# A change to a kernel

A Trainium2 kernel in raw Bass. Each change is traced through the code before it is run; then its result is given, and at the end why.

## The inputs

From the reference program:

~~~python
kernel_name = 'mk_conv_seq_d2_conv_nchw128_r2_251faa'
~~~

The reference program's inputs, by name, type and shape:

~~~text
x: float32 [8, 64, 64, 64]
L0_conv_k_td: float32 [9, 64, 64]
L0_conv_k_dt: float32 [9, 64, 64]
L0_conv_k_lr: float32 [9, 64, 64]
L0_conv_k_rl: float32 [9, 64, 64]
L1_conv_w_fc1: float32 [16, 64]
L1_conv_ln1_w: float32 [16]
L1_conv_ln1_b: float32 [16]
L1_conv_w_fc2: float32 [1600, 16]
L1_conv_ln2_w: float32 [64]
L1_conv_ln2_b: float32 [64]
L1_conv_w_expand: float32 [256, 64]
L1_conv_w_shrink: float32 [64, 256]
L1_conv_grn_gamma: float32 [256]
L1_conv_grn_beta: float32 [256]
~~~

## The kernel

This version passes the check below. Parts that the changes do not touch are left out, as marked.

~~~python
import math
from contextlib import ExitStack
import concourse.bass as bass
from concourse import mybir
F32 = mybir.dt.float32
F32R = mybir.dt.float32r
BF16 = mybir.dt.bfloat16
ALU = mybir.AluOpType
ACT = mybir.ActivationFunctionType
AX = mybir.AxisListType
P = 128
B, C, H, W = 8, 64, 64, 64
TAPS = 9
REACH = 2
OFFSETS = 2 * REACH + 1
WP, HP = W // 2, H // 2
PADDED = WP + 2 * REACH
LINE = B * WP
UNROLL = 12
ROWS_A_LOAD = 4
# ... lines 21 to 26 left out
CR, CE = C // 4, 4 * C
HALVES = CE // P
# ... lines 29 to 31 left out
UNITS = 2 * B
ROWS = HP // 2
UCOLS = ROWS * W
CROWS = ROWS // 2
COLS = CROWS * W
SUBS = 2
STAT_COLS = UCOLS // 4 // SUBS
XW, XJ = W + K - 1, HP + 2
PE_TAPS = [(1, s) for s in range(K)]
DVE_TAPS = [("cross", 0), ("cross", 1), ("cross", 3), ("cross", 4), ("up", 0), ("up", 4), ("down", 0), ("down", 4),
# ... lines 42 to 44 left out
ACT_TAPS = [MIDDLE + SIDES, MIDDLE[::-1] + SIDES]
def build(nc, x, k_td, k_dt, k_lr, k_rl, fc1, ln1_w, ln1_b, fc2, ln2_w, ln2_b,
          expand, shrink, gamma, beta, out):
    with ExitStack() as ctx:
        ctx.enter_context(nc.allow_non_contiguous_dma(reason="small parameters and rows of images"))
        psum = ctx.enter_context(nc.psum_tensor("psum", [P, 8, 512], F32))
        bank = [psum[:, i, :] for i in range(8)]
        def sb(name, shape, dt=F32):
            return ctx.enter_context(nc.sbuf_tensor(name, shape, dt))
        kept = dict(
            x=sb("x", [P, B, HP, W]),
            ident=sb("ident", [P, P]),
            ident_half=sb("ident_half", [P, C]),
            centre=sb("centre", [P, 2, C]),
# ... lines 59 to 65 left out
            expand_t=sb("expand_t", [P, HALVES, P]),
            shrink_t=sb("shrink_t", [P, HALVES, C]),
            ln2=sb("ln2", [P, 2]),
            gamma=sb("gamma", [P, HALVES]),
            beta=sb("beta", [P, HALVES]),
# ... lines 71 to 74 left out
def scans(nc, bank, kept, x, kernels, fc1, ln1_w, ln1_b, fc2, ln2_w, ln2_b,
          expand, shrink, gamma, beta):
    ident = kept["ident"]
# ... lines 78 to 80 left out
    with ExitStack() as ctx:
        def sb(name, shape, dt=F32):
            return ctx.enter_context(nc.sbuf_tensor(name, shape, dt))
# ... lines 84 to 97 left out
        ln2 = kept["ln2"]
# ... lines 99 to 123 left out
        def line(s, r):
            image = by_w if s < 2 else by_h
# ... lines 126 to 147 left out
        def _(sp):
# ... lines 149 to 174 left out
            for h in range(2):
                sp.dma_start(fc2_in[C * h:C * h + C, :],
                             fc2.rearrange("(c t) r -> c (t r)", t=K * K)).then_inc(params, 16)
                sp.dma_start(expand_in[:, :, h, :],
                             expand.rearrange("(m o) c -> o m c", m=HALVES)).then_inc(params, 16)
# ... lines 180 to 184 left out
            sp.dma_start(kept["gamma"][:, :], gamma.rearrange("(m o) -> o m", m=HALVES)).then_inc(params, 16)
            sp.dma_start(kept["beta"][:, :], beta.rearrange("(m o) -> o m", m=HALVES)).then_inc(params, 16)
            for i, v in enumerate((ln1_w, ln1_b)):
                sp.dma_start(kept["ln1_wb"][:, i, :],
                             v.rearrange("(a r) -> a r", a=1).to_broadcast([B, CR])).then_inc(params, 16)
# ... lines 190 to 193 left out
        def _(pool):
            pool.memset(ident[:, :], 0.0).then_inc(ident_zero, 1)
# ... lines 196 to 200 left out
            pool.memset(kept["centre"][:, :, :], 0.0).then_inc(consts, 1)
# ... lines 202 to 204 left out
            pool.affine_select(out=own, in_=own, compare_op=ALU.is_ge, fill=0.0, base=0,
                               pattern=[[-CR, T_GROUP]], channel_multiplier=1).then_inc(mask_step, 1)
            pool.wait_ge(mask_step, 2)
            pool.affine_select(out=own, in_=own, compare_op=ALU.is_ge, fill=0.0, base=CR - 1,
                               pattern=[[CR, T_GROUP]], channel_multiplier=-1).then_inc(mask_step, 1)
# ... lines 210 to 216 left out
            def add_line(n, last_line):
                pool.wait_ge(line_done, n)
                pool.wait_ge(summed, n - first[3])
                pool.tensor_tensor(line_sum, line_sum, last_line, ALU.add).then_inc(summed, 1)
# ... lines 221 to 228 left out
            pool.tensor_copy(line_sum, line(3, W - 1)).then_inc(summed, 1)
# ... lines 230 to 232 left out
        def _(act):
            def spread(i, n, part):
                g, p, v = part // 2, part % 2, n % STAGES
                load = STAGES * i + n
                rows = (by_w[:, :, ROWS_A_LOAD * load:ROWS_A_LOAD * (load + 1), :] if isinstance(i, int) else
# ... lines 238 to 245 left out
            def turn(r, j, hp, count):
                if count is not None:
                    act.wait_ge(line_done, count)
                for p in range(2):
# ... lines 250 to 254 left out
                    src = (by_w[C * p:C * p + C, :, r, :] if isinstance(r, int) else
                           by_w[C * p:C * p + C, :, bass.ds(r, 1), :].rearrange("c b a i -> c b (a i)"))
                    act.activation(dst, src, ACT.Copy).then_inc(turned, 1)
# ... lines 258 to 287 left out
            act.activation(kept["expand_t"][:, :, :],
                           prep_ps[0][:, 0:HALVES * P].rearrange("p (m o) -> p m o", m=HALVES), ACT.Copy)
            n = T_GROUPS - 1
            act.activation(kept["fc2_t"][:, 0:n, :], prep_ps[2][:, 0:n * P].rearrange("k (g c) -> k g c", c=P), ACT.Copy)
            act.activation(kept["fc2_t"][0:CR, n, :], prep_ps[2][0:CR, n * P:(n + 1) * P], ACT.Copy)
            act.wait_ge(line_done, first[3])
            act.activation(kept_line(3, W - 1), line(3, W - 1), ACT.Copy)
        @block.vector
        def _(dve):
# ... lines 297 to 303 left out
            def split_low(s):
                dve.tensor_tensor(taps_lo[:, s, :, :], taps[:, s, :, :, :].rearrange("p d o c -> p d (o c)"),
                                  taps_hi[:, s, :, :].bitcast(F32), ALU.subtract).then_inc(taps_ready, 1)
            def split_later(s):
                dve.wait_ge(later_high, s)
                split_low(s)
# ... lines 310 to 313 left out
            split_low(0)
            def prepare_constants():
                dve.wait_ge(consts, 1)
                dve.memset(kept["pick"][0:C, SUBS - 1:SUBS], 1.0 / C)
                dve.memset(kept["pick"][C:P, 2 * SUBS - 1:2 * SUBS], 1.0 / C)
                dve.wait_ge(ident_ready, 1)
                dve.tensor_tensor(kept["ident_half"][:, :], ident[:, 0:C], ident[:, C:P], ALU.add)
                dve.wait_ge(params, 16 * N_PARAMS)
                for hp in range(2):
                    half = slice(C * hp, C * hp + C)
                    dve.tensor_scalar(kept["centre"][half, hp, :], ident[half, half], 1.0 / C, ln2[half, 0:1],
                                      ALU.subtract, ALU.mult)
            part = slice(REACH, REACH + WP)
            as_lines = lambda t: t.rearrange("p (b i) -> p b i", b=B)
            def keep_line(s, k, slot):
                made = (slot + 1) % SLOTS
                dve.wait_ge(low_ready, first[s] + k + 1)
                dve.tensor_tensor(kept_line(s, row_of(s, k)), line_hi[:, made, :, part].bitcast(F32),
                                  line_lo[:, made, :, part].bitcast(F32), ALU.add).then_inc(line_done, 1)
            def high(s, k, slot):
# ... lines 334 to 339 left out
                dve.scalar_tensor_tensor(out=line_hi[:, (slot + 1) % SLOTS, :, part],
                                         in0=as_lines(line_ps[slot][:, 0:LINE]), scalar=0.0,
                                         in1=x_line, op0=ALU.max, op1=ALU.add).then_inc(high_ready, 1)
            def low(s, k, slot):
# ... lines 344 to 346 left out
                dve.scalar_tensor_tensor(out=line_lo[:, (slot + 1) % SLOTS, :, part],
                                         in0=as_lines(line_ps[slot][:, 0:LINE]), scalar=0.0,
                                         in1=as_lines(rest[:, slot % 2, :]), op0=ALU.max,
                                         op1=ALU.add).then_inc(low_ready, 1)
# ... lines 351 to 380 left out
        def _(pe):
            def main_product(s, k, slot):
# ... lines 383 to 385 left out
                for d in range(OFFSETS):
                    mm = pe.matmul(line_ps[slot][:, 0:LINE], taps_hi[:, s, d, :],
                                   line_hi[:, slot, :, d:d + WP], start=(d == 0), stop=(d == OFFSETS - 1))
                mm.then_inc(main_done, 1)
            def low_products(s, k, slot):
# ... lines 391 to 397 left out
                for d in range(OFFSETS):
                    mm = pe.matmul(line_ps[slot][:, 0:LINE], taps_hi[:, s, d, :],
                                   line_lo[:, slot, :, d:d + WP], start=False, stop=(d == OFFSETS - 1),
                                   skip_group_check=True)
                mm.then_inc(low_done, 1)
# ... lines 403 to 414 left out
            def prepare():
                pe.wait_ge(params, 16 * N_PARAMS)
                pe.wait_ge(ident_ready, 1)
                for m in range(HALVES):
                    pe.transpose(prep_ps[0][:, m * P:(m + 1) * P],
                                 expand_in[:, m, :, :].rearrange("o a c -> o (a c)"), ident[:, :])
                for m in range(HALVES):
                    pe.transpose(prep_ps[1][:, m * C:(m + 1) * C], shrink_in[:, m * P:(m + 1) * P], ident[0:C, 0:C])
                pe.transpose(prep_ps[1][:, HALVES * C:HALVES * C + CR], fc1_in[:, :, :].rearrange("r a c -> r (a c)"),
                             ident[0:CR, 0:CR])
                for g in range(T_GROUPS):
                    n = min(P, K * K * CR - g * P)
                    mm = pe.transpose(prep_ps[2][0:n, g * P:(g + 1) * P], fc2_in[:, g * P:g * P + n], ident[:, :])
                mm.then_inc(prep_mm, 1)
# ... lines 429 to 439 left out
def block_two(nc, psum, kept, out):
    x = kept["x"]
    conv_ps, exp_ps, out_ps, stat_ps = psum[:, 0:4, :], psum[:, 4:6, :], psum[:, 6, :], psum[:, 7, :]
    acc = conv_ps.rearrange("p (u c) (j w) -> p u (c j) w", u=2, w=W)
    with ExitStack() as ctx:
        def sb(name, shape, dt=F32):
            return ctx.enter_context(nc.sbuf_tensor(name, shape, dt))
        def sem(name):
            return ctx.enter_context(nc.semaphore(name))
        N_DVE, N_ACT = len(DVE_TAPS) + 1, len(ACT_TAPS[0])
        PART_STEPS = N_ACT - 1
        VAR_STEPS = 2
        WIDE = 3
        INNERS = 2
        EXP_SETS = 2
        LAST = UNITS - 1
        FREE_CONV = 4 * (LAST - 1)
        RESP_STEPS = 5
        x_hi = sb("x_hi", [P, 2, ROWS, XW], F32R)
        x_lo = sb("x_lo", [P, 2, ROWS, XW], F32R)
        dyn_hi = sb("dyn_hi", [P, 2, len(PE_TAPS), 2, C], F32R)
# ... lines 461 to 468 stand in the diff
        var = sb("var", [P, STAT_COLS])
        std = sb("std", [P, STAT_COLS])
        rstd = sb("rstd", [P, 2, STAT_COLS])
        rstd_wide = sb("rstd_wide", [P, UCOLS])
# ... lines 473 to 479 stand in the diff
        expand_bias = sb("expand_bias", [P, HALVES])
        out_bias = sb("out_bias", [P, 1])
        eps_col = sb("eps_col", [P, 1])
        pooled = sb("pooled", [P, B])
        hid = sb("hid", [B, 3, CR])
        hid_each = squares[0:B, 0:T_GROUP * CR].rearrange("b (t r) -> b t r", t=T_GROUP)
        hid_stat = sb("hid_stat", [B, 4])
        hid_own = squares[:, 256:256 + T_GROUP * B].rearrange("p (t b) -> p t b", t=T_GROUP)
# ... lines 488 to 492 left out
        rstd_dram = nc.dram_tensor("rstd_dram", [2, P, STAT_COLS], F32, kind="Internal").ap()
        pads = sem("pads")
        weights_mm = sem("weights_mm")
# ... lines 496 to 498 left out
        hid_var = sem("hid_var")
        hid_sd = sem("hid_sd")
# ... lines 501 to 510 left out
        conv_done = sem("conv_done")
        tap_step = sem("tap_step")
        prod_ready = sem("prod_ready")
        part_step = sem("part_step")
# ... lines 515 to 522 left out
        spread_made = sem("spread_made")
        wide_done = sem("wide_done")
        normed_ready = sem("normed_ready")
        exp_done = sem("exp_done")
        gelu_done = sem("gelu_done")
        energy_ready = sem("energy_ready")
        energy_summed = sem("energy_summed")
# ... lines 530 to 535 left out
        SLOTS_RUN = range(-1, UNITS)
        def place(u, kind, col):
            b, h = u // 2, u % 2
            dw = col - 2
            w0, w1 = max(0, -dw), min(W, W - dw)
            j0, j1 = ROWS * h, ROWS * (h + 1)
            if kind == "up":
                lo = max(j0, 1)
                return (x[:, b, lo - 1:j1 - 1, w0 + dw:w1 + dw], slice(lo - j0, ROWS), slice(w0, w1),
                        tap_all[:, col, b:b + 1])
            if kind == "down":
                hi = min(j1, HP - 1)
                return (x[:, b, j0 + 1:hi + 1, w0 + dw:w1 + dw], slice(0, hi - j0), slice(w0, w1),
                        tap_all[:, (K - 1) * K + col, b:b + 1])
            return crossed[:, h, :, w0 + dw:w1 + dw], slice(0, ROWS), slice(w0, w1), tap_cross[:, col, b:b + 1]
        def exp_set(e):
            first = 4 if e < FREE_CONV else (4, 0)[(e - FREE_CONV) % EXP_SETS]
            return psum[:, first:first + 2, :]
        def out_bank(k):
            if k < 2 * (LAST - 3):
                return out_ps
# ... lines 557 to 562 stand in the diff
        @block.sync
        def _(sp):
            o = out.rearrange("b c (j p) w -> b p c j w", p=2)
            def cross(u):
                b, h = u // 2, u % 2
                if u >= 2:
                    sp.wait_ge(tap_step, N_DVE * (u - 1))
                lo, hi = max(ROWS * h - 1, 0), min(ROWS * (h + 1) + 1, HP)
                sp.dma_start(crossed[0:C, h, ROWS - (ROWS * (h + 1) - 1 - lo):ROWS, :],
                             x[C:P, b, lo:ROWS * (h + 1) - 1, :]).then_inc(crossed_loaded[h], 16)
                sp.dma_start(crossed[C:P, h, 0:hi - ROWS * h - 1, :],
                             x[0:C, b, ROWS * h + 1:hi, :]).then_inc(crossed_loaded[h], 16)
            def store(u):
                b, j = u // 2, ROWS * (u % 2)
                sp.wait_ge(finished, 2 * (u + 1))
                for p in range(2):
                    sp.dma_start(o[b, p][:, j:j + ROWS, :], x[C * p:C * p + C, b, j:j + ROWS, :]).then_inc(stored, 16)
            def store_chunk(u, c):
                b, j = u // 2, ROWS * (u % 2) + CROWS * c
                sp.wait_ge(finished, 2 * u + c + 1)
                for p in range(2):
                    sp.dma_start(o[b, p][:, j:j + CROWS, :], x[C * p:C * p + C, b, j:j + CROWS, :]).then_inc(stored, 16)
            def spread_rstd(u):
# ... lines 586 to 592 left out
                rows = rstd_dram[u % 2].rearrange("(g q) n -> g (q n)", g=4)
                for h in range(2):
                    mine = rows[:, SUBS * h * STAT_COLS:SUBS * (h + 1) * STAT_COLS].rearrange("(a g) n -> a g n", a=1)
                    sp.dma_start(rstd_wide[C * h:C * h + C, :].rearrange("p (g n) -> p g n", g=4),
                                 mine.to_broadcast([C, 4, SUBS * STAT_COLS])).then_inc(rstd_spread, 16)
            cross(0)
            for s in SLOTS_RUN:
                if s - 1 in range(UNITS):
# ... lines 601 to 603 left out
                if s + 2 < UNITS:
# ... lines 605 to 607 left out
            for u in range(LAST - 1, UNITS):
                for c in range(2):
                    store_chunk(u, c)
            sp.wait_ge(stored, 32 * (UNITS + 2))
        @block.gpsimd
        def _(pool):
            for t in (x_hi, x_lo):
                for w in (0, W + 2):
                    pool.memset(t[:, :, :, w:w + 2].bitcast(F32), 0.0)
            pool.memset(eps_col[:, :], EPS).then_inc(pads, 1)
            def split_high(u):
                pool.wait_ge(conv_done, 2 * (u - 1))
                pool.tensor_copy(x_hi[:, u % 2, :, 2:2 + W],
                                 x[:, u // 2, ROWS * (u % 2):ROWS * (u % 2 + 1), :]).then_inc(xhi_ready, 1)
            def split_low(u):
                pool.wait_ge(xhi_ready, u + 1)
                pool.tensor_tensor(x_lo[:, u % 2, :, 2:2 + W], x[:, u // 2, ROWS * (u % 2):ROWS * (u % 2 + 1), :],
                                   x_hi[:, u % 2, :, 2:2 + W].bitcast(F32), ALU.subtract).then_inc(xlo_ready, 1)
            def add_part(u, rows, cols, other):
                dst = part[:, u % 2, rows, cols]
# ... lines 628 to 634 stand in the diff
            def make_dyn(b):
                shape = [P, 2 * len(PE_TAPS), C]
                diagonal = kept["ident_half"][:, :].rearrange("p (a c) -> p a c", a=1).to_broadcast(shape)
                if b >= 2:
                    pool.wait_ge(conv_done, 4 * (b - 1))
                for t, full in ((tap_hi, dyn_hi), (tap_lo, dyn_lo)):
                    t = t[:, b, :, :].bitcast(F32).rearrange("p t (o a) -> p (t o) a", a=1).to_broadcast(shape)
                    last = pool.tensor_tensor(full[:, b % 2, :, :, :].rearrange("p t o c -> p (t o) c"),
                                              diagonal, t, ALU.mult)
                last.then_inc(dyn_ready, 1)
            def norm(u):
                pool.wait_ge(rstd_spread, 32 * (u + 1))
                if u > 0:
                    pool.wait_ge(exp_done, 4 * u)
                image = inner[:, u % INNERS, :, :].rearrange("p j w -> p (j w)")
                pool.tensor_tensor(normed[:, :], image, rstd_wide[:, :], ALU.mult).then_inc(normed_ready, 1)
            pool.wait_ge(taps_known, 1)
            pool.wait_ge(dyn_ready, 1)
            def make_spread():
                pool.wait_ge(part_step, PART_STEPS * UNITS)
                for k in range(SUBS):
                    row = kept["ident"][:, :].rearrange("p (g h k a) -> p g h k a", g=4, k=SUBS, a=1)[:, :, 0:2, k, :]
                    pool.tensor_copy(spread[:, :, k, :].rearrange("p g (h c) -> p g h c", c=C),
                                     row.to_broadcast([P, 4, 2, C])).then_inc(spread_made, 1)
            for s in range(UNITS):
                e = s - 2
                if e >= 0:
                    norm(e)
                for n in range(1, N_ACT):
                    add_product(s, n)
                if s + 2 < UNITS:
                    split_high(s + 2)
                    split_low(s + 2)
# ... lines 668 to 672 left out
        def _(act):
            def split_high(u):
                act.activation(x_hi[:, u % 2, :, 2:2 + W], x[:, u // 2, ROWS * (u % 2):ROWS * (u % 2 + 1), :],
                               ACT.Copy).then_inc(xhi_ready, 1)
            def product(u, n):
                src, rows, cols, weight = place(u, *ACT_TAPS[u % 2][n])
                if n == 0:
                    if u > 1:
                        act.wait_ge(tap_step, N_DVE * (u - 1))
                    dst = part[:, u % 2, rows, cols]
                else:
                    if u >= 1:
                        act.wait_ge(part_step, PART_STEPS * (u - 1) + n)
                    dst = prod[:, n - 1, rows, cols]
                act.activation(dst, src, ACT.Copy, scale=weight).then_inc(prod_ready, 1)
            def square(u):
                act.wait_ge(tap_step, N_DVE * (u + 1))
                if u > 0:
                    act.wait_ge(stats_done, u)
                act.activation(squares[:, :], inner[:, u % INNERS, :, :].rearrange("p j w -> p (j w)"),
                               ACT.Square).then_inc(squared, 1)
            def square_mean(u):
                act.wait_ge(stats_done, u + 1)
                act.activation(mean_sq[:, :], stat_ps[:, 0:STAT_COLS], ACT.Square).then_inc(mean_squared, 1)
            def root(u):
# ... lines 698 to 700 left out
                act.activation(std[:, :], var[:, :], ACT.Sqrt, bias=eps_col[:, :]).then_inc(std_ready, 1)
            def root_energy(b):
                act.wait_ge(energy_summed, b + 1)
                if b > 0:
                    act.wait_ge(resp_step, RESP_STEPS * b)
# ... lines 706 to 714 stand in the diff
                act.wait_ge(gelu_done, 4 * u + 2 * (m + 1))
                if h == 0 and b > 0:
                    act.wait_ge(energy_summed, b)
# ... lines 718 to 735 stand in the diff
                if n in range(UNITS):
                    add_squares(n, 1)
                if w in range(UNITS):
                    square(w)
                if s + 1 < UNITS:
                    product(s + 1, 0)
                if w in range(UNITS):
                    square_mean(w)
                    root(w)
                if n in range(UNITS) and n % 2 == 1:
                    root_energy(n // 2)
                for i, between in enumerate(((1, 2), (), (3, 4), ())):
                    if e in range(UNITS):
                        gelu(e, i // 2, i % 2)
                    if i == 1 and e in range(UNITS):
                        add_squares(e, 0)
# ... lines 752 to 762 stand in the diff
                    add_squares(LAST - 1, 0)
            for i in range(4):
                gelu(LAST, i // 2, i % 2)
            root_energy(B - 1)
        @block.vector
        def _(dve):
            n_chain = [0]
            def link(ins):
                n_chain[0] += 1
                ins.then_inc(chain, 1)
                dve.wait_ge(chain, n_chain[0])
            def split_low(u):
                dve.wait_ge(xhi_ready, u + 1)
                dve.tensor_tensor(x_lo[:, u, :, 2:2 + W], x[:, 0, ROWS * u:ROWS * (u + 1), :],
                                  x_hi[:, u, :, 2:2 + W].bitcast(F32), ALU.subtract).then_inc(xlo_first, 1)
            def make_dyn():
                shape = [P, 2 * len(PE_TAPS), C]
                diagonal = kept["ident_half"][:, :].rearrange("p (a c) -> p a c", a=1).to_broadcast(shape)
                for t, full, ready in ((tap_hi, dyn_hi, dyn_first), (tap_lo, dyn_lo, dyn_ready)):
                    t = t[:, 0, :, :].bitcast(F32).rearrange("p t (o a) -> p (t o) a", a=1).to_broadcast(shape)
                    dve.tensor_tensor(full[:, 0, :, :, :].rearrange("p t o c -> p (t o) c"),
                                      diagonal, t, ALU.mult).then_inc(ready, 1)
            def add_part(u):
                dve.wait_ge(part_step, PART_STEPS * (u + 1))
                dve.wait_ge(tap_step, N_DVE * u + N_DVE - 1)
                if u >= INNERS:
                    dve.wait_ge(normed_ready, u - INNERS + 1)
                dve.scalar_tensor_tensor(out=inner[:, u % INNERS, :, :], in0=part[:, u % 2, :, :], scalar=1.0,
# ... lines 791 to 815 stand in the diff
                    dve.wait_ge(std_ready, u)
                squares_mean = stat_ps[:, STAT_COLS:2 * STAT_COLS]
                dve.tensor_tensor(var[:, :], squares_mean, mean_sq[:, :], ALU.subtract).then_inc(var_step, 1)
                dve.wait_ge(var_step, VAR_STEPS * u + 1)
                dve.scalar_tensor_tensor(out=var[:, :], in0=var[:, :], scalar=0.0, in1=squares_mean, op0=ALU.max,
                                         op1=ALU.min).then_inc(var_step, 1)
            def make_rstd(u):
                dve.wait_ge(std_ready, u + 1)
                if u > 1:
                    dve.wait_ge(rstd_stored[u % 2], 16 * (u // 2))
# ... lines 826 to 844 stand in the diff
                dve.wait_ge(resp_mean, b + 1)
                dve.tensor_scalar(resp[:, 2, 0:1], resp_col(b), EPS, None, ALU.add).then_inc(resp_step, 1)
                dve.wait_ge(resp_step, n + 1)
                dve.reciprocal(resp[:, 3, 0:1], resp[:, 2, 0:1]).then_inc(resp_step, 1)
                dve.wait_ge(resp_step, n + 2)
                gamma, factor = (gamma_ps, factor_ps) if b < B - 1 else (kept["gamma"][:, :], resp[:, 5, :])
                dve.scalar_tensor_tensor(out=resp[:, 4, :], in0=resp[:, 1, :], scalar=resp[:, 3, 0:1],
                                         in1=gamma, op0=ALU.mult, op1=ALU.mult).then_inc(resp_step, 1)
                dve.wait_ge(resp_step, n + 3)
                dve.tensor_scalar(factor, resp[:, 4, :], 1.0, None, ALU.add).then_inc(resp_step, 1)
                dve.wait_ge(resp_step, n + 4)
                shape = [P, HALVES, C]
                dve.tensor_tensor(shrink_now[:, :, :], kept["shrink_t"][:, :, :],
                                  factor.rearrange("p (m a) -> p m a", a=1).to_broadcast(shape),
                                  ALU.mult).then_inc(resp_step, 1)
            def finish(u, c):
                k = 2 * u + c
                b, j = u // 2, ROWS * (u % 2) + CROWS * c
                dve.wait_ge(out_done, k + 1)
# ... lines 864 to 869 stand in the diff
            link(dve.memset(crossed[C:P, 1, ROWS - 1, :], 0.0))
            dve.wait_ge(pool_mm, 1)
            link(dve.tensor_reduce(hid_stat[:, 0:1], out_ps[0:B, 0:CR], AX.X, ALU.add))
            link(dve.tensor_scalar(hid_stat[:, 0:1], hid_stat[:, 0:1], 1.0 / CR, None, ALU.mult))
# ... lines 874 to 880 stand in the diff
                                          in1=kept["ln1_wb"][:, 0, :], op0=ALU.mult, op1=ALU.mult))
            shape = [B, T_GROUP, CR]
            dve.tensor_tensor(hid_each[:, :, :], hid[:, 2:3, :].to_broadcast(shape),
                              kept["ln1_wb"][:, 1:2, :].to_broadcast(shape), ALU.add).then_inc(hid_ready, 1)
            dve.wait_ge(pool_mm, 2)
            shape = [P, T_GROUP, B]
            dve.tensor_tensor(hid_own[:, :, :],
# ... lines 888 to 893 stand in the diff
            for pi in range(2):
                half = slice(C * pi, C * pi + C)
                for po in range(2):
                    row = pi - po + 2
                    last = dve.tensor_copy(tap[half, :, :, po].rearrange("p b s -> p s b"),
                                           tap_all[half, row * K:(row + 1) * K, :])
            link(last)
            link(dve.tensor_copy(tap_hi[:, :, :, :], tap[:, :, :, :]))
            link(dve.tensor_tensor(tap_lo[:, :, :, :], tap[:, :, :, :], tap_hi[:, :, :, :].bitcast(F32), ALU.subtract))
            make_dyn()
# ... lines 904 to 910 stand in the diff
                def take(n):
                    if s in range(UNITS):
                        for i in range(taken[0], min(taken[0] + n, N_DVE)):
# ... lines 914 to 916 left out
                if v >= 0:
                    finish(v, 0)
                take(2)
                if n in range(UNITS) and n % 2 == 1:
                    sum_energy(n // 2)
                if w in range(UNITS):
                    make_var(w)
                take(1)
                if w in range(UNITS):
                    make_rstd(w)
                take(1)
                if v >= 0:
                    finish(v, 1)
                take(1)
# ... lines 931 to 970 stand in the diff
                      kept["ident"][0:B, 0:B], start=True, stop=True).then_inc(pool_mm, 1)
            pe.wait_ge(own_ready, 1)
            for g in range(T_GROUPS):
                n = min(T_GROUP, K * K - T_GROUP * g)
# ... lines 975 to 980 stand in the diff
                c, piece = divmod(piece, PIECES)
                if piece == 0 and c == 0:
                    if u >= 2:
                        pe.wait_ge(tap_step, N_DVE * (u - 1))
                        pe.wait_ge(xlo_ready, u - 1)
                    else:
                        pe.wait_ge(pads, 1)
# ... lines 988 to 992 left out
                products = [(n, part) for n in range(len(PE_TAPS)) for part in range(3)]
                per = len(products) // PIECES
                for n, part in products[per * piece:per * (piece + 1)]:
                    _, col = PE_TAPS[n]
                    if (u, c, n, part) == (0, 0, 0, 2):
                        pe.wait_ge(dyn_ready, 1)
                    weight, image = ((dyn_hi, x_hi), (dyn_hi, x_lo), (dyn_lo, x_hi))[part]
                    mm = pe.matmul(conv_ps[:, 2 * (u % 2) + c, :], weight[:, b % 2, n, :, :].rearrange("p o c -> p (o c)"),
                                   image[:, u % 2, CROWS * c:CROWS * (c + 1), col:col + W],
                                   start=((n, part) == products[0]), stop=((n, part) == products[-1]))
                if piece == PIECES - 1:
                    mm.then_inc(conv_done, 1)
            def statistics(u):
# ... lines 1006 to 1008 left out
                flat = inner[:, u % INNERS, :, :].rearrange("p j w -> p (j w)")
                for n, image in enumerate((flat, squares)):
                    for k in range(SUBS):
                        for g in range(4):
                            at = (g * SUBS + k) * STAT_COLS
                            mm = pe.matmul(stat_ps[32 * g:32 * g + 32, n * STAT_COLS:(n + 1) * STAT_COLS],
                                           kept["pick"][:, SUBS - 1 - k:SUBS - 1 - k + 32],
                                           image[:, at:at + STAT_COLS], start=(k == 0), stop=(k == SUBS - 1))
                mm.then_inc(stats_done, 1)
            def widen(c):
                if c == 0:
                    pe.wait_ge(rstd_ready, UNITS)
                    pe.wait_ge(spread_made, SUBS)
                    pe.wait_ge(tap_step, N_DVE * UNITS)
                for g in range(2):
                    for k in range(SUBS):
                        at = (g * SUBS + k) * STAT_COLS
                        mm = pe.matmul(psum[:, 2 + c, at:at + STAT_COLS], spread[:, 2 * c + g, k, :], rstd[:, LAST % 2, :],
                                       start=True, stop=True)
                mm.then_inc(wide_done, 1)
            def expand(u, m, c):
                e = 4 * u + 2 * m + c
                if e == 0:
                    pe.wait_ge(weights_ready, 1)
                if m == 0 and (c == 0 or u == LAST):
                    pe.wait_ge(normed_ready, u + 1 + c)
                if e == FREE_CONV + 1:
                    pe.wait_ge(tap_step, N_DVE * LAST)
                if 0 < e <= FREE_CONV:
                    pe.wait_ge(gelu_done, e)
                elif e >= FREE_CONV + EXP_SETS:
# ... lines 1040 to 1046 stand in the diff
                pe.wait_ge(resp_root, b + 1)
                if b > 0:
                    pe.wait_ge(resp_step, RESP_STEPS * b)
                for m in range(HALVES):
                    mm = pe.matmul(resp_col(b), kept["mean_ce"][:, :].to_broadcast([P, P]), resp[:, 1, m:m + 1],
                                   start=(m == 0), stop=(m == HALVES - 1))
                mm.then_inc(resp_mean, 1)
            def shrink(u, c):
# ... lines 1055 to 1058 left out
                elif k < 2 * (LAST - 3) + 1:
                    pe.wait_ge(finished, k)
                elif k < 4 * (B - 1):
                    pe.wait_ge(finished, k - 1)
# ... lines 1063 to 1069 stand in the diff
                u, w, e, n, v = s + 1, s - 1, s - 2, s - 3, s - 5
                def conv(piece):
                    if u < UNITS:
                        convolve(u, piece)
                def at_e(m, c):
                    if e in range(UNITS):
                        expand(e, m, c)
# ... lines 1077 to 1082 left out
                if w in range(UNITS):
# ... lines 1084 to 1089 left out
                if n in range(UNITS) and n % 2 == 1:
# ... lines 1091 to 1097 left out
            expand(LAST - 1, 0, 0)
            expand(LAST - 1, 0, 1)
            shrink(LAST - 4, 1)
            respond(B - 2)
# ... lines 1102 to 1113 stand in the diff
            for u in (LAST - 1, LAST):
                for c in range(2):
                    shrink(u, c)
_INS = ['x', 'L0_conv_k_td', 'L0_conv_k_dt', 'L0_conv_k_lr', 'L0_conv_k_rl', 'L1_conv_w_fc1', 'L1_conv_ln1_w',
# ... lines 1118 to 1136 left out
~~~

## The check

Each version is built for the chip and then run in the instruction-level simulator with its race detector on. The run must end, and the outputs must be finite and agree with the reference within bounds. A version can fail by a data race, a semaphore race, a deadlock, NaN or inf, wrong values, a read of memory that it has not written, or a refusal by the build. The simulator fills memory that was never written with NaN and refuses most reads of bytes that still belong to an earlier tile. The race detector takes semaphore waits and drains, with what follows from them, as order. Queue order serves between TensorE's matmuls and transposes, except in the row-tile case below; on another engine it does not order a compute instruction's write after an earlier compute instruction's read, whatever the distance. It also counts as data races, when nothing orders them, two engines on one PSUM bank and 32-partition quadrant, reads included; two matmuls from different row tiles of one tiling mode into one bank and quadrant; and two Pool instructions in which different Q7 cores both read or both write the same 16 partitions, the cores being counted from each operand's start partition. A wait on an engine's compute instruction covers its earlier compute instructions. Most reads of SBUF or PSUM bytes last written under another tensor's name are refused, padding included.

## Change 1, to the kernel above

~~~diff
--- before.py
+++ after.py
@@ -461,8 +461,9 @@
         dyn_lo = sb("dyn_lo", [P, 2, len(PE_TAPS), 2, C], F32R)
         crossed = sb("crossed", [P, 2, ROWS, W])
         prod = sb("prod", [P, PART_STEPS, ROWS, W])
-        spread = prod[:, 0, :, :].rearrange("p j w -> p (j w)").rearrange("p (g k c) -> p g k c", k=SUBS, c=P)
         part = sb("part", [P, 2, ROWS, W])
+        spread = part[:, 0, :, :].rearrange("p j w -> p (j w)").rearrange("p (g k c) -> p g k c", k=SUBS, c=P)
+        last_wide = prod[:, :, :, :].rearrange("p (m h) j w -> p m h (j w)", m=HALVES)
         inner = sb("inner", [P, INNERS, ROWS, W])
         squares = sb("squares", [P, UCOLS])
         mean_sq = sb("mean_sq", [P, STAT_COLS])
@@ -473,7 +474,7 @@
         normed = sb("normed", [P, UCOLS])
         dump = sb("dump", [P, 2 * UCOLS], BF16)
         wide = sb("wide", [P, HALVES, 2, WIDE, UCOLS])
-        energy = sb("energy", [P, HALVES, 2])
+        energy = sb("energy", [P, HALVES, 3])
         resp = sb("resp", [P, 6, HALVES])
         shrink_now = sb("shrink_now", [P, HALVES, C])
         expand_w = sb("expand_w", [P, HALVES, P])
@@ -557,6 +558,8 @@
             return psum[:, (6, 7, 6, 7, 4, 5, 0, 1)[k - 2 * (LAST - 3)], :]
         gamma_ps = stat_ps[:, 2 * STAT_COLS + 4:2 * STAT_COLS + 4 + HALVES]
         factor_ps = stat_ps[:, 2 * STAT_COLS + 8:2 * STAT_COLS + 8 + HALVES]
+        def grown(u):
+            return wide[:, :, :, u % WIDE, :] if u < LAST else last_wide
         def resp_col(b):
             return stat_ps[:, 2 * STAT_COLS:2 * STAT_COLS + 1] if b < B - 1 else psum[:, 3, 0:1]
         block = ctx.enter_context(nc.Block())
@@ -628,7 +631,7 @@
                 pool.tensor_tensor(dst, dst, other, ALU.add).then_inc(part_step, 1)
             def add_product(u, n):
                 _, rows, cols, _ = place(u, *ACT_TAPS[u % 2][n])
-                pool.wait_ge(prod_ready, N_ACT * (u + 1))
+                pool.wait_ge(prod_ready, N_ACT * u + n + 1)
                 if u + n > 1:
                     pool.wait_ge(part_step, PART_STEPS * u + n - 1)
                 add_part(u, rows, cols, prod[:, n - 1, rows, cols])
@@ -706,9 +709,9 @@
                 act.activation(resp[:, 1, :], resp[:, 0, :], ACT.Sqrt).then_inc(resp_root, 1)
             def gelu(u, m, c):
                 act.wait_ge(exp_done, 4 * u + 2 * m + c + 1)
-                if m == 0 and u >= WIDE:
+                if m == 0 and WIDE <= u < LAST:
                     act.wait_ge(out_done, 2 * (u - WIDE) + c + 1)
-                act.activation(wide[:, m, :, u % WIDE, c * COLS:(c + 1) * COLS], exp_set(4 * u + 2 * m + c),
+                act.activation(grown(u)[:, m, :, c * COLS:(c + 1) * COLS], exp_set(4 * u + 2 * m + c),
                                ACT.Gelu, bias=expand_bias[:, m:m + 1]).then_inc(gelu_done, 1)
             def add_squares(u, m):
                 b, h = u // 2, u % 2
@@ -718,18 +721,19 @@
                 if u + m > 0:
                     act.wait_ge(energy_ready, 2 * u + m)
                 act.activation(dump[:, :].rearrange("p (a n) -> p a n", a=2),
-                               wide[:, m, :, u % WIDE, :], ACT.Square,
+                               grown(u)[:, m, :, :], ACT.Square,
                                accum_out=energy[:, m, h:h + 1]).then_inc(energy_ready, 1)
+            act.activation(mean_sq[:, 0:1], kept["ident"][:, 0:1], ACT.Sqrt)
+            act.wait_ge(pads, 1)
+            act.wait_ge(hid_var, 1)
+            act.activation(hid_stat[:, 2:3], hid_stat[:, 1:2], ACT.Sqrt, bias=eps_col[0:B, :],
+                           scale=1.0 / CR).then_inc(hid_sd, 1)
             split_high(0)
             split_high(1)
-            act.wait_ge(pads, 1)
             act.wait_ge(weights_mm, 1)
             act.activation(expand_w[:, :, :], exp_ps[:, 0, 0:HALVES * P].rearrange("p (m o) -> p m o", m=HALVES), ACT.Copy)
             act.activation(expand_bias[:, :], exp_ps[:, 1, 0:HALVES], ACT.Copy)
             act.activation(out_bias[:, :], exp_ps[:, 1, HALVES:HALVES + 1], ACT.Copy).then_inc(weights_ready, 1)
-            act.wait_ge(hid_var, 1)
-            act.activation(hid_stat[:, 2:3], hid_stat[:, 1:2], ACT.Sqrt, bias=eps_col[0:B, :],
-                           scale=1.0 / CR).then_inc(hid_sd, 1)
             act.wait_ge(taps_known, 1)
             for s in SLOTS_RUN:
                 w, e, n = s - 1, s - 2, s - 3
@@ -752,11 +756,11 @@
                     for p in between:
                         if s + 1 < UNITS:
                             product(s + 1, p)
-            add_squares(LAST - 2, 1)
             square(LAST)
+            act.activation(hid_stat[:, 0:1], eps_col[0:B, :], ACT.Sqrt)
             square_mean(LAST)
+            root_energy(B - 2)
             root(LAST)
-            root_energy(B - 2)
             for i in range(4):
                 gelu(LAST - 1, i // 2, i % 2)
                 if i == 1:
@@ -791,25 +795,41 @@
                                          in1=acc[:, u % 2, :, :], op0=ALU.mult, op1=ALU.add).then_inc(tap_step, 1)
             def take_tap(u, i):
                 if i == N_DVE - 1:
-                    return add_part(u)
+                    return add_part(u) if u > 0 else add_first_part()
                 src, rows, cols, weight = place(u, *DVE_TAPS[i])
                 if i == 0:
-                    dve.wait_ge(conv_done, 2 * (u + 1))
+                    dve.wait_ge(conv_done, 1 if u == 0 else 2 * (u + 1))
                     dve.wait_ge(crossed_loaded[u % 2], 32 * (u // 2 + 1))
                 else:
                     dve.wait_ge(tap_step, N_DVE * u + i)
                 if u == 0:
-                    src, rows = src[:, CROWS - rows.start:rows.stop - rows.start, :], slice(CROWS, rows.stop)
+                    src, rows = src[:, 0:CROWS - rows.start, :], slice(rows.start, CROWS)
                 here = acc[:, u % 2, rows, cols]
                 dve.scalar_tensor_tensor(out=here, in0=src, scalar=weight, in1=here, op0=ALU.mult,
                                          op1=ALU.add).then_inc(tap_step, 1)
-            def first_chunk():
-                dve.wait_ge(conv_done, 1)
+            def second_chunk():
                 dve.wait_ge(crossed_loaded[0], 32)
-                for i in range(N_DVE - 1):
+                src, rows, cols, weight = place(0, *DVE_TAPS[-1])
+                first_acc = out_ps.rearrange("p (j w) -> p j w", w=W)
+                link(dve.tensor_scalar(first_acc[:, 0:rows.stop - CROWS, cols], src[:, CROWS - rows.start:rows.stop - rows.start, :],
+                                       weight, None, ALU.mult))
+                for i in range(N_DVE - 2):
                     src, rows, cols, weight = place(0, *DVE_TAPS[i])
-                    here = acc[:, 0, rows.start:CROWS, cols]
-                    link(dve.scalar_tensor_tensor(out=here, in0=src[:, 0:CROWS - rows.start, :], scalar=weight, in1=here, op0=ALU.mult, op1=ALU.add))
+                    here = first_acc[:, 0:rows.stop - CROWS, cols]
+                    ins = dve.scalar_tensor_tensor(out=here, in0=src[:, CROWS - rows.start:rows.stop - rows.start, :],
+                                                   scalar=weight, in1=here, op0=ALU.mult, op1=ALU.add)
+                    link(ins)
+            def add_first_part():
+                dve.wait_ge(part_step, PART_STEPS)
+                dve.wait_ge(conv_done, 2)
+                dve.wait_ge(tap_step, N_DVE - 1)
+                second = inner[:, 0, CROWS:ROWS, :]
+                link(dve.scalar_tensor_tensor(out=second, in0=part[:, 0, CROWS:ROWS, :], scalar=1.0,
+                                              in1=out_ps.rearrange("p (j w) -> p j w", w=W), op0=ALU.mult, op1=ALU.add))
+                link(dve.scalar_tensor_tensor(out=second, in0=second, scalar=1.0, in1=acc[:, 0, CROWS:ROWS, :],
+                                              op0=ALU.mult, op1=ALU.add))
+                dve.scalar_tensor_tensor(out=inner[:, 0, 0:CROWS, :], in0=part[:, 0, 0:CROWS, :], scalar=1.0,
+                                         in1=acc[:, 0, 0:CROWS, :], op0=ALU.mult, op1=ALU.add).then_inc(tap_step, 1)
             def make_var(u):
                 dve.wait_ge(mean_squared, u + 1)
                 if u > 0:
@@ -826,19 +846,24 @@
                 dve.reciprocal(rstd[:, u % 2, :], std[:, :]).then_inc(rstd_ready, 1)
             def norm(c):
                 dve.wait_ge(wide_done, c + 1)
-                dve.wait_ge(exp_done, 4 * LAST)
-                dve.tensor_tensor(normed[:, c * COLS:(c + 1) * COLS],
+                dve.tensor_tensor(squares[:, c * COLS:(c + 1) * COLS],
                                   inner[:, LAST % INNERS, c * CROWS:(c + 1) * CROWS, :].rearrange("p j w -> p (j w)"),
                                   psum[:, 2 + c, :], ALU.mult).then_inc(normed_ready, 1)
             def add_squares(u, m):
                 dve.wait_ge(gelu_done, 4 * u + 2 * (m + 1))
                 dve.wait_ge(energy_ready, 2 * u + m)
-                dve.wait_ge(energy_summed, B - 1)
-                grown = wide[:, m, :, u % WIDE, :]
-                dve.tensor_tensor_reduce(dump[:, :].rearrange("p (a n) -> p a n", a=2), grown, grown, 1.0, 0.0,
+                dve.wait_ge(energy_summed, u // 2)
+                image = grown(u)[:, m, :, :]
+                dve.tensor_tensor_reduce(dump[:, :].rearrange("p (a n) -> p a n", a=2), image, image, 1.0, 0.0,
                                          ALU.mult, ALU.add, energy[:, m, u % 2:u % 2 + 1]).then_inc(energy_ready, 1)
+            def add_squares_chunk(c):
+                dve.wait_ge(gelu_done, 4 * LAST + 3 + c)
+                dve.wait_ge(energy_ready, 2 * LAST + 1 + c)
+                image = grown(LAST)[:, 1, :, c * COLS:(c + 1) * COLS]
+                dve.tensor_tensor_reduce(dump[:, 0:2 * COLS].rearrange("p (a n) -> p a n", a=2), image, image, 1.0, 0.0,
+                                         ALU.mult, ALU.add, energy[:, 1, 1 + c:2 + c]).then_inc(energy_ready, 1)
             def sum_energy(b):
-                dve.wait_ge(energy_ready, 4 * (b + 1))
+                dve.wait_ge(energy_ready, 4 * (b + 1) + (b == B - 1))
                 dve.tensor_reduce(resp[:, 0, :], energy[:, :, :], AX.X, ALU.add).then_inc(energy_summed, 1)
             def respond(b):
                 n = RESP_STEPS * b
@@ -864,6 +889,7 @@
                 here = x[:, b, j:j + CROWS, :].rearrange("p j w -> p (j w)")
                 dve.scalar_tensor_tensor(out=here, in0=out_bank(k), scalar=out_bias[:, :], in1=here,
                                          op0=ALU.add, op1=ALU.add).then_inc(finished, 1)
+            dve.memset(energy[:, :, 2:3], 0.0)
             dve.tensor_reduce(pooled[:, :], kept["line_sum"][:, :, :], AX.X, ALU.add).then_inc(pooled_ready, 1)
             dve.memset(crossed[0:C, 0, 0, :], 0.0)
             dve.tensor_copy(gamma_ps, kept["gamma"][:, :])
@@ -874,7 +900,6 @@
             link(dve.tensor_scalar(hid[:, 0, :], out_ps[0:B, 0:CR], hid_stat[:, 0:1], None, ALU.subtract))
             dve.tensor_tensor_reduce(hid[:, 1, :], hid[:, 0, :], hid[:, 0, :], 1.0, 0.0, ALU.mult, ALU.add,
                                      hid_stat[:, 1:2]).then_inc(hid_var, 1)
-            split_low(0)
             dve.wait_ge(hid_sd, 1)
             link(dve.reciprocal(hid_stat[:, 3:4], hid_stat[:, 2:3]))
             link(dve.scalar_tensor_tensor(out=hid[:, 2, :], in0=hid[:, 0, :], scalar=hid_stat[:, 3:4],
@@ -888,6 +913,7 @@
                               out_ps[:, 2 * CR:2 * CR + B].rearrange("p (a b) -> p a b", a=1).to_broadcast(shape),
                               kept["own_t"][:, :].rearrange("p (t a) -> p t a", a=1).to_broadcast(shape),
                               ALU.mult).then_inc(own_ready, 1)
+            split_low(0)
             split_low(1)
             dve.wait_ge(pool_mm, 3)
             link(dve.tensor_copy(tap_all[:, :, :].rearrange("p t b -> p (t b)"), stat_ps[:, 0:K * K * B]))
@@ -904,7 +930,7 @@
             dve.tensor_copy(tap_cross[0:C, :, :], tap_all[0:C, K:2 * K, :])
             link(dve.tensor_copy(tap_cross[C:P, :, :], tap_all[C:P, 3 * K:4 * K, :]))
             dve.sem_inc(taps_known, 1)
-            first_chunk()
+            second_chunk()
             for s in SLOTS_RUN:
                 w, n, v = s - 1, s - 3, s - 5
                 taken = [0]
@@ -931,40 +957,41 @@
                 if n in range(UNITS) and n % 2 == 1:
                     respond(n // 2)
                 take(N_DVE)
-            finish(LAST - 4, 0)
+            add_squares(LAST - 2, 1)
             sum_energy(B - 2)
             make_var(LAST)
+            finish(LAST - 4, 0)
             make_rstd(LAST)
             finish(LAST - 4, 1)
             respond(B - 2)
             norm(0)
             norm(1)
+            add_squares(LAST - 1, 1)
             finish(LAST - 3, 0)
-            add_squares(LAST - 1, 1)
+            add_squares(LAST, 0)
+            add_squares_chunk(0)
+            add_squares_chunk(1)
+            sum_energy(B - 1)
             finish(LAST - 3, 1)
-            add_squares(LAST, 0)
-            finish(LAST - 2, 0)
-            add_squares(LAST, 1)
-            sum_energy(B - 1)
             respond(B - 1)
-            finish(LAST - 2, 1)
-            for u in (LAST - 1, LAST):
+            for u in (LAST - 2, LAST - 1, LAST):
                 for c in range(2):
                     finish(u, c)
         @block.tensor
         def _(pe):
             pe.wait_ge(pooled_ready, 1)
             pe.matmul(out_ps[0:B, 0:CR], pooled[:, :], kept["fc1_t"][:, :], start=True, stop=True).then_inc(pool_mm, 1)
-            for m in range(HALVES):
-                pe.matmul(exp_ps[:, 0, m * P:(m + 1) * P], kept["centre"][:, :, :].rearrange("p o c -> p (o c)"),
-                          kept["expand_t"][:, m, :], start=True, stop=True)
-            for m in range(HALVES):
-                pe.matmul(exp_ps[:, 1, m:m + 1], kept["expand_t"][0:C, m, :], kept["ln2"][0:C, 1:2], start=True, stop=True)
-            for hp in range(2):
+            def fold_weights():
                 for m in range(HALVES):
-                    mm = pe.matmul(exp_ps[C * hp:C * hp + C, 1, HALVES:HALVES + 1], kept["shrink_t"][:, m, :],
-                                   kept["beta"][:, m:m + 1], start=(m == 0), stop=(m == HALVES - 1))
-            mm.then_inc(weights_mm, 1)
+                    pe.matmul(exp_ps[:, 0, m * P:(m + 1) * P], kept["centre"][:, :, :].rearrange("p o c -> p (o c)"),
+                              kept["expand_t"][:, m, :], start=True, stop=True)
+                for m in range(HALVES):
+                    pe.matmul(exp_ps[:, 1, m:m + 1], kept["expand_t"][0:C, m, :], kept["ln2"][0:C, 1:2], start=True, stop=True)
+                for hp in range(2):
+                    for m in range(HALVES):
+                        mm = pe.matmul(exp_ps[C * hp:C * hp + C, 1, HALVES:HALVES + 1], kept["shrink_t"][:, m, :],
+                                       kept["beta"][:, m:m + 1], start=(m == 0), stop=(m == HALVES - 1))
+                mm.then_inc(weights_mm, 1)
             pe.wait_ge(hid_ready, 1)
             pe.matmul(out_ps[:, 2 * CR:2 * CR + B],
                       hid_each[:, :, :].rearrange("b t r -> b (t r)"),
@@ -975,6 +1002,7 @@
                 mm = pe.matmul(stat_ps[:, g * T_GROUP * B:(g * T_GROUP + n) * B], kept["fc2_t"][0:n * CR, g, :],
                                hid_own[0:n * CR, 0:n, :].rearrange("k t b -> k (t b)"), start=True, stop=True)
             mm.then_inc(pool_mm, 1)
+            fold_weights()
             PIECES = 3
             def convolve(u, piece):
                 b = u // 2
@@ -1040,7 +1068,8 @@
                     pe.wait_ge(gelu_done, e - EXP_SETS + 1)
                 for hp in range(2):
                     half = slice(C * hp, C * hp + C)
-                    mm = pe.matmul(exp_set(e)[:, hp, :], expand_w[half, m, :], normed[half, c * COLS:(c + 1) * COLS],
+                    image = normed if u < LAST else squares
+                    mm = pe.matmul(exp_set(e)[:, hp, :], expand_w[half, m, :], image[half, c * COLS:(c + 1) * COLS],
                                    start=True, stop=True)
                 mm.then_inc(exp_done, 1)
             def respond(b):
@@ -1063,7 +1092,7 @@
                 for m in range(HALVES):
                     for hp in range(2):
                         mm = pe.matmul(out_bank(k)[C * hp:C * hp + C, :], shrink_now[:, m, :],
-                                       wide[:, m, hp, u % WIDE, c * COLS:(c + 1) * COLS],
+                                       grown(u)[:, m, hp, c * COLS:(c + 1) * COLS],
                                        start=(m == 0), stop=(m == HALVES - 1))
                 mm.then_inc(out_done, 1)
             for s in SLOTS_RUN:
@@ -1102,12 +1131,13 @@
             widen(0)
             widen(1)
             expand(LAST - 1, 1, 0)
+            expand(LAST - 1, 1, 1)
+            expand(LAST, 0, 0)
+            expand(LAST, 0, 1)
             shrink(LAST - 3, 0)
-            expand(LAST - 1, 1, 1)
+            expand(LAST, 1, 0)
+            expand(LAST, 1, 1)
             shrink(LAST - 3, 1)
-            for m in range(HALVES):
-                for c in range(2):
-                    expand(LAST, m, c)
             shrink(LAST - 2, 0)
             shrink(LAST - 2, 1)
             respond(B - 1)
~~~

### Trace

1. Hunks in order.
 - `spread` moves from `prod[:, 0]` to `part[:, 0]`; `last_wide` views `prod`.
 - `energy` gains a third column; `grown(u)` selects `wide` or `last_wide`.
 - Pool `add_product` waits `N_ACT * u + n + 1`.
 - ACT: `gelu` and `add_squares` use `grown`; two dummy Sqrt; the `hid_sd` root moves earlier; the tail loses `add_squares(LAST - 2, 1)`; `root_energy(B - 2)` moves before `root(LAST)`.
 - DVE: unit 0's second half accumulates in `out_ps` (bank 6); `add_first_part`; `norm` writes `squares`; `add_squares_chunk`; `split_low(0)` and the tail are reordered.
 - PE: `fold_weights` moves later; `expand(LAST)` reads `squares`; the tail is reordered.

2. Sizes. HP = 32, ROWS = 16, UCOLS = 1024, CROWS = 8, COLS = 512, UNITS = 16, LAST = 15. The `between` tuples name products 1 to 4, so N_ACT = 5 and PART_STEPS = 4. `prod` [P,4,16,64] becomes [P,2,2,1024], the shape of one `wide` slot. `spread` needs 4·2·128 = 1024 columns, one `part` slot. `energy` grows by 8 bytes a partition.

3. Finer Pool wait. ACT issues products 0..4 in order, so product n of unit u is increment 5u+n+1, the value awaited. Product 0 seeds `part` and is covered. Overwriting `prod` slot n-1 waits `part_step` 4(u-1)+n, the add that read it. The counts agree.

4. Startup. ACT now waits `hid_var` before `split_high(0)`. DVE raises `hid_var` without needing `xhi_ready`, since `split_low(0)` now stands after `own_ready`. PE reaches `fold_weights` after `hid_ready` and `own_ready`, neither needing `weights_mm`. No cycle. The first dummy reads `kept["ident"]`, filled in the first part, with values 0 and 1; its target `mean_sq` is rewritten by `square_mean`, which waits `stats_done`, downstream of ACT's later `xhi_ready`.

5. Unit 0, second half. Does the first `tensor_scalar` cover all of bank 6? It uses `DVE_TAPS[-1]`, whose entry is left out; only a tap at column 2 gives cols 0..64. The printed lines do not settle this. The remaining `range(N_DVE - 2)` taps accumulate, each linked. For "up", rows.start = 1 and src offset 7..15 gives 8 rows, correct. Earlier DVE reads of bank 6 (`hid_own`) precede `own_ready`, and a linked wait follows; PE is meanwhile in banks 4, 5 and 0 to 3. Operands are one SBUF and one PSUM tensor, fp32 out, legal.

6. Unit 0, first half. Taps wait `conv_done` 1 and touch rows under 8, which is bank 0; PE's second chunk is bank 1. `add_first_part` waits `conv_done` 2 before reading bank 1, and `part_step` 4. Increments are N_DVE-1 taps plus one, so `tap_step` reaches N_DVE, and the two linked halves come before it.

7. Energy counts. `add_squares(13,1)` waits 27 and gives 28; `sum_energy(6)` waits 28. ACT's (14,0) gives 29, DVE's (14,1) 30, (15,0) 31, chunks 32 and 33; `sum_energy(7)` waits 33. Columns: unit 15 is h = 1, so chunk 0 fills `energy[:,1,1]` and chunk 1 fills column 2, zeroed at the start. `energy_summed` waits become 6 for unit 13 and 7 for 14 and 15, the previous image's sum in each case. `dump` writers are serialised by the same `energy_ready` values.

8. Does `root_energy(B - 2)` before `root(LAST)` expose bank 7? PE `respond(6)` writes `resp_col` in bank 7 while `make_var(15)` reads `stat_ps` there. Formerly `resp_root` came after `root(15)`, hence after `make_var`. Now PE first runs `shrink(LAST - 4, 1)`, k = 23, whose `pe.wait_ge(finished, k)` needs `finish(11,0)`, which the new DVE order places after `make_var(LAST)`. A wait on it covers the earlier reads. ACT's `square_mean` read precedes `root_energy`. Ordered, provided the omitted first branch does not catch k = 23.

9. `norm` into `squares`. Its old reader is PE `statistics(15)`; `wide_done` comes from later PE matmuls and covers it. Dropping `exp_done` is then harmless, since `normed` is no longer overwritten. `expand(15)` waits `normed_ready` 16 and 17.

10. Gelu of unit 15 into `prod`. Pool's last reads give `part_step` 64, which `make_spread` awaits; then `spread_made`, `widen`, `norm`, `expand`, `exp_done`. That closes it without `out_done`.

11. Tail progress. PE: e = 58 waits `gelu_done` 57, 59 waits 58, 60 waits 59 and normed 16, 61 waits 60. `shrink(12,0)` waits `resp_step` 35, given by DVE `respond(6)`, which stands after `finish(11,1)` and before `norm`. e = 62 and 63 wait 61 and 62. `shrink(12,1)` k = 25 waits 24; `shrink(13,0)` waits 25; `shrink(13,1)` waits 26, given by `finish(12,1)`, which precedes DVE `respond(7)`. PE `respond(7)` follows, and its `resp_mean` covers the old reads of `shrink_now`. ACT `gelu(14)` waits `out_done` 24 from `shrink(11,1)`, whose wait is met by `finish(11,0)`. `statistics(LAST)` does not appear in the printed tail, so it sits in lines left out before it; `make_var(15)` can then finish. No cycle.

12. `spread` in `part[:, 0]`. Slot 0 was last read by DVE `add_part(14)`, which raises `tap_step` to 15·N_DVE. `make_spread` waits only `part_step` 64. Does that imply the read? `product(15,0)` waits `tap_step` N_DVE·14, and products 1 to 4 wait Pool's adds of unit 14; Pool's `norm(13)` waits the rstd of unit 13. None includes 15·N_DVE. The old place, `prod[:, 0]`, had Pool as its only reader.

13. What may still close step 12: `norm(LAST - 1)` must run on Pool after the loop (the loop ends at e = 13, and `expand(14)` needs `normed_ready` 15). It waits `rstd_spread` 480, downstream of `square(14)`, which waits `tap_step` 15·N_DVE. If it stands before `make_spread()`, the read is ordered; if after, nothing printed orders it. The calls are in lines 668 to 672, left out.

14. Weighing. No printed line contains a certain fault. The riskiest new access is Pool's write of `spread` over `part[:, 0]`, closed by `pool.wait_ge(rstd_spread, 32 * (u + 1))` in `norm(14)` if that call comes first. The forecast is a pass, with a data race on `part` as the main alternative and an incomplete first tap a smaller one.

Verdict before the run: it passes the check (chance of passing: 62 in 100).

### Result

The version failed with a data race.

~~~text
RaceCondition: Single-core race (core 0)
WRITE(part) without proper synchronization with prior op READ(part) which is DVE instruction #1084, but this WRITE is only synchronized with DVE instructions through #1072.
Prior Instruction I-5772 : DVE TensorScalarPtr wait:S[normed_ready]>=13 out=[dt.float32@inner_set:[[2048, 128], [1, 1024]]] in=[dt.float32@part_set:[[2048, 128], [1, 1024]], 1, dt.float32@psum_set:[[4096, 128], [1, 1024]]] op0=AluOpType.mult reverse0=False op1=AluOpType.add reverse1=False apply_transpose=False is_tensor_scalar_addr=False is_scalar_tensor_tensor=True is_tensor_tensor_scan=False negate_second_output=False  update:S[tap_step]++1
Current Instruction I-4537 :  PL TensorCopy wait:S[part_step]>=64 out=[dt.float32@part_set:[[2048, 128], [256, 4], [1, 128]]] in=[dt.float32@ident_set:[[128, 128], [32, 4], [2, 2], [0, 64]]]  update:S[spread_made]++1
~~~

## Trying a fix

Step 12 found this fault: the refused `spread` copy (I-4537) waits only `part_step` >= 64, while DVE #1084 (I-5772), `add_part(14)`, reads `part[:, 0]`. DVE order stops at #1072. Pool must await unit 14's last `tap_step` increment, `N_DVE * LAST`, before `make_spread` writes; this keeps the new placement.

~~~diff
--- before.py
+++ after.py
@@ -656,4 +656,5 @@
             def make_spread():
                 pool.wait_ge(part_step, PART_STEPS * UNITS)
+                pool.wait_ge(tap_step, N_DVE * LAST)
                 for k in range(SUBS):
                     row = kept["ident"][:, :].rearrange("p (g h k a) -> p g h k a", g=4, k=SUBS, a=1)[:, :, 0:2, k, :]
~~~

`add_part(14)` raises `tap_step` to exactly `N_DVE * LAST`, so both `spread` copies follow its read. It needs `normed_ready` 13 and `part_step` 60, both raised earlier on Pool, so no cycle appears. Unit 15 uses the other `part` slot. The run may still hide a fault in the reordered tail, or an incomplete first tap in bank 6, since its entry is left out; both weigh less than a pass. Chance of passing: 84 in 100.

The patched version passed the check.

The run confirms that the added `tap_step` wait removes the race and that the reordered tail passes with the rest; the patched version was not run on a chip. The patch cures the fault and keeps the new placement. The retained `part_step` wait is no longer needed for `spread`: `add_part(14)` already awaited the additions to its slot, and unit 15 uses slot 1. No hunk was tested alone.

## Why change 1 failed

A write over a buffer must be ordered, by a wait or a chain of waits, after every earlier read of it on another engine. The Trainium skill's architecture page calls unsynced concurrent access to one memory a real hazard. The old home, `prod[:, 0]`, was read by Pool alone, so Pool's own count served. With the read unordered, a chip could overwrite unit 14's partial sums first; not run there.

The trace in hindsight. Step 13 found a possible rescue, `norm(14)` running before `make_spread()`, and step 14 forecast a pass on it: "closed by ... if that call comes first". That order was assumed, not shown, and the message shows that no such order covered the read. No printed line ordered the pair, which should have put the race first.

Step 10 routes the reuse of `prod` through `make_spread`'s `part_step` wait. A sturdier link is `widen`'s `pe.wait_ge(tap_step, N_DVE * UNITS)`: `add_part(15)`, which completes that count, waits `part_step` 64. It holds in the patched version too. Step 5's doubt about the first tap stands on lines that the patch leaves alone, and the patched version passed.

To carry over. When a scratch view moves to another buffer, list that buffer's readers and writers on every engine and check that the waits before the first write come after the last access on each engine, directly or through a chain. A wait on the writer's own engine's counter covers another engine's read only if a chain of waits and increments leads from that read to the awaited count.
